# Reordering the tensor queue around chunk 2's first layer and chunk 1's output layer in the DLRM tower kernel

A Trainium2 kernel in raw Bass, reviewed for correctness before it was run.

## The reference

~~~python
import numpy as np
import jax
import jax.numpy as jnp
def _softmax(x, axis=-1):
    return jax.nn.softmax(x, axis=axis)
def _gelu(x):
    return jax.nn.gelu(x, approximate=True)
def _silu(x):
    return jax.nn.silu(x)
def _sigmoid(x):
    return jax.nn.sigmoid(x)
def _layernorm(x, axis=-1, eps=1e-05):
    m = jnp.mean(x, axis=axis, keepdims=True)
    v = jnp.var(x, axis=axis, keepdims=True)
    return (x - m) / jnp.sqrt(v + eps)
def _scatter_add(tgt, idx, src, axis=0):
    return tgt.at[idx].add(src)
def _segment_sum(src, seg, n):
    return jax.ops.segment_sum(src, seg, n)
kernel_name = 'mk_dlrm_tower_d1_rec_r8_f4bc77'
def setup_inputs(seed: int=0):
    np.random.seed(seed)
    _w = jnp.asarray
    def _rec_inputs():
        import jax
        import jax.numpy as jnp
        _tk = jax.random.key(seed)
        dense_ctx = jax.random.normal(jax.random.fold_in(_tk, 190), (512, 16), jnp.float32)
        ids = jnp.stack([jax.random.randint(jax.random.fold_in(_tk, 200 + f), (512,), 0, v, jnp.int32) for f, v in enumerate([1000, 1250, 125000, 12500, 1000, 1250, 1250, 1250, 1000, 12500, 1000, 1000, 1000, 12500, 1000, 1000, 1250, 12500, 1000, 1000, 12500, 1250, 1000, 12500, 1000, 1000, 12500])], axis=1)
        tbl_0 = 0.05 * jax.random.normal(jax.random.fold_in(_tk, 500 + 0), (1000, 128), jnp.float32)
        tbl_1 = 0.05 * jax.random.normal(jax.random.fold_in(_tk, 500 + 1), (1250, 128), jnp.float32)
        tbl_2 = 0.05 * jax.random.normal(jax.random.fold_in(_tk, 500 + 2), (125000, 128), jnp.float32)
        tbl_3 = 0.05 * jax.random.normal(jax.random.fold_in(_tk, 500 + 3), (12500, 128), jnp.float32)
        tbl_4 = 0.05 * jax.random.normal(jax.random.fold_in(_tk, 500 + 4), (1000, 128), jnp.float32)
        tbl_5 = 0.05 * jax.random.normal(jax.random.fold_in(_tk, 500 + 5), (1250, 128), jnp.float32)
        tbl_6 = 0.05 * jax.random.normal(jax.random.fold_in(_tk, 500 + 6), (1250, 128), jnp.float32)
        tbl_7 = 0.05 * jax.random.normal(jax.random.fold_in(_tk, 500 + 7), (1250, 128), jnp.float32)
        tbl_8 = 0.05 * jax.random.normal(jax.random.fold_in(_tk, 500 + 8), (1000, 128), jnp.float32)
        tbl_9 = 0.05 * jax.random.normal(jax.random.fold_in(_tk, 500 + 9), (12500, 128), jnp.float32)
        tbl_10 = 0.05 * jax.random.normal(jax.random.fold_in(_tk, 500 + 10), (1000, 128), jnp.float32)
        tbl_11 = 0.05 * jax.random.normal(jax.random.fold_in(_tk, 500 + 11), (1000, 128), jnp.float32)
        tbl_12 = 0.05 * jax.random.normal(jax.random.fold_in(_tk, 500 + 12), (1000, 128), jnp.float32)
        tbl_13 = 0.05 * jax.random.normal(jax.random.fold_in(_tk, 500 + 13), (12500, 128), jnp.float32)
        tbl_14 = 0.05 * jax.random.normal(jax.random.fold_in(_tk, 500 + 14), (1000, 128), jnp.float32)
        tbl_15 = 0.05 * jax.random.normal(jax.random.fold_in(_tk, 500 + 15), (1000, 128), jnp.float32)
        tbl_16 = 0.05 * jax.random.normal(jax.random.fold_in(_tk, 500 + 16), (1250, 128), jnp.float32)
        tbl_17 = 0.05 * jax.random.normal(jax.random.fold_in(_tk, 500 + 17), (12500, 128), jnp.float32)
        tbl_18 = 0.05 * jax.random.normal(jax.random.fold_in(_tk, 500 + 18), (1000, 128), jnp.float32)
        tbl_19 = 0.05 * jax.random.normal(jax.random.fold_in(_tk, 500 + 19), (1000, 128), jnp.float32)
        tbl_20 = 0.05 * jax.random.normal(jax.random.fold_in(_tk, 500 + 20), (12500, 128), jnp.float32)
        tbl_21 = 0.05 * jax.random.normal(jax.random.fold_in(_tk, 500 + 21), (1250, 128), jnp.float32)
        tbl_22 = 0.05 * jax.random.normal(jax.random.fold_in(_tk, 500 + 22), (1000, 128), jnp.float32)
        tbl_23 = 0.05 * jax.random.normal(jax.random.fold_in(_tk, 500 + 23), (12500, 128), jnp.float32)
        tbl_24 = 0.05 * jax.random.normal(jax.random.fold_in(_tk, 500 + 24), (1000, 128), jnp.float32)
        tbl_25 = 0.05 * jax.random.normal(jax.random.fold_in(_tk, 500 + 25), (1000, 128), jnp.float32)
        tbl_26 = 0.05 * jax.random.normal(jax.random.fold_in(_tk, 500 + 26), (12500, 128), jnp.float32)
        _rk = jax.random.fold_in(_tk, 7)
        W_top1 = 0.0521996 * jax.random.normal(jax.random.fold_in(_tk, 801), (367, 512), jnp.float32)
        W_top2 = 0.0441942 * jax.random.normal(jax.random.fold_in(_tk, 802), (512, 256), jnp.float32)
        W_top3 = 0.0625 * jax.random.normal(jax.random.fold_in(_tk, 803), (256, 1), jnp.float32)
        b_top1 = jnp.zeros((512,), jnp.float32)
        b_top2 = jnp.zeros((256,), jnp.float32)
        return (dense_ctx, ids, tbl_0, tbl_1, tbl_2, tbl_3, tbl_4, tbl_5, tbl_6, tbl_7, tbl_8, tbl_9, tbl_10, tbl_11, tbl_12, tbl_13, tbl_14, tbl_15, tbl_16, tbl_17, tbl_18, tbl_19, tbl_20, tbl_21, tbl_22, tbl_23, tbl_24, tbl_25, tbl_26, W_top1, b_top1, W_top2, b_top2, W_top3)
    dense_ctx, ids, tbl_0, tbl_1, tbl_2, tbl_3, tbl_4, tbl_5, tbl_6, tbl_7, tbl_8, tbl_9, tbl_10, tbl_11, tbl_12, tbl_13, tbl_14, tbl_15, tbl_16, tbl_17, tbl_18, tbl_19, tbl_20, tbl_21, tbl_22, tbl_23, tbl_24, tbl_25, tbl_26, W_top1, b_top1, W_top2, b_top2, W_top3 = _rec_inputs()
    def _L0_rec_setup():
        import jax, jax.numpy as jnp
        import numpy as np
        NUM_FEAS = 27
        key = jax.random.key(seed)
        inputs = jax.random.normal(key, (4096, NUM_FEAS, 128), dtype=jnp.float32)
        return {'inputs': inputs}
    _L0_rec_all = _L0_rec_setup()
    _L0_rec_in = {k: v for k, v in _L0_rec_all.items() if k in ()}
    del _L0_rec_all
    return {'dense_ctx': dense_ctx, 'ids': ids, 'tbl_0': tbl_0, 'tbl_1': tbl_1, 'tbl_2': tbl_2, 'tbl_3': tbl_3, 'tbl_4': tbl_4, 'tbl_5': tbl_5, 'tbl_6': tbl_6, 'tbl_7': tbl_7, 'tbl_8': tbl_8, 'tbl_9': tbl_9, 'tbl_10': tbl_10, 'tbl_11': tbl_11, 'tbl_12': tbl_12, 'tbl_13': tbl_13, 'tbl_14': tbl_14, 'tbl_15': tbl_15, 'tbl_16': tbl_16, 'tbl_17': tbl_17, 'tbl_18': tbl_18, 'tbl_19': tbl_19, 'tbl_20': tbl_20, 'tbl_21': tbl_21, 'tbl_22': tbl_22, 'tbl_23': tbl_23, 'tbl_24': tbl_24, 'tbl_25': tbl_25, 'tbl_26': tbl_26, 'W_top1': W_top1, 'b_top1': b_top1, 'W_top2': W_top2, 'b_top2': b_top2, 'W_top3': W_top3}
def reference(dense_ctx, ids, tbl_0, tbl_1, tbl_2, tbl_3, tbl_4, tbl_5, tbl_6, tbl_7, tbl_8, tbl_9, tbl_10, tbl_11, tbl_12, tbl_13, tbl_14, tbl_15, tbl_16, tbl_17, tbl_18, tbl_19, tbl_20, tbl_21, tbl_22, tbl_23, tbl_24, tbl_25, tbl_26, W_top1, b_top1, W_top2, b_top2, W_top3):
    import jax
    import jax.numpy as jnp
    def _L0_rec_ref(inputs):
        import jax, jax.numpy as jnp
        import numpy as np
        NUM_FEAS = 27
        n = inputs.shape[1]
        dot = jnp.einsum('bnd,bmd->bnm', inputs, inputs)
        iu, ju = jnp.triu_indices(n, k=1)
        return dot[:, iu, ju]
    e = jnp.stack([tbl_0[ids[:, 0]], tbl_1[ids[:, 1]], tbl_2[ids[:, 2]], tbl_3[ids[:, 3]], tbl_4[ids[:, 4]], tbl_5[ids[:, 5]], tbl_6[ids[:, 6]], tbl_7[ids[:, 7]], tbl_8[ids[:, 8]], tbl_9[ids[:, 9]], tbl_10[ids[:, 10]], tbl_11[ids[:, 11]], tbl_12[ids[:, 12]], tbl_13[ids[:, 13]], tbl_14[ids[:, 14]], tbl_15[ids[:, 15]], tbl_16[ids[:, 16]], tbl_17[ids[:, 17]], tbl_18[ids[:, 18]], tbl_19[ids[:, 19]], tbl_20[ids[:, 20]], tbl_21[ids[:, 21]], tbl_22[ids[:, 22]], tbl_23[ids[:, 23]], tbl_24[ids[:, 24]], tbl_25[ids[:, 25]], tbl_26[ids[:, 26]]], axis=1)
    z = _L0_rec_ref(e)
    z = z.reshape(z.shape[0], -1)
    h = jnp.concatenate([z, dense_ctx], axis=1)
    h = jnp.maximum(h @ W_top1 + b_top1, 0.0)
    h = jnp.maximum(h @ W_top2 + b_top2, 0.0)
    y = h @ W_top3
    return y
_drawn_inputs = setup_inputs
def setup_inputs(seed=0):
    import zlib
    import numpy as np
    out = dict(_drawn_inputs(seed))
    spreads = {'b_top1': (0.0, 0.1), 'b_top2': (0.0, 0.1)}
    factors = {}
    for name, (base, spread) in spreads.items():
        noise = np.random.default_rng([zlib.crc32(name.encode()), seed]).standard_normal(out[name].shape)
        drawn = base * np.exp(spread * noise) if base else spread * noise
        out[name] = jnp.asarray(drawn.astype(out[name].dtype))
    for name, factor in factors.items():
        out[name] = (out[name] * factor).astype(out[name].dtype)
    return out
~~~

## The kernel before

This version passed the check below.

~~~python
from contextlib import ExitStack
import concourse.bass as bass
from concourse import mybir
NF = 27
P = 128
ONE_HOT = (11, 12, 14, 15, 18, 19, 24, 25, 10)
FIRST_CHUNK = {10: 1}
def dlrm_tower(nc, dense_ctx, ids, tables, w_top1, b_top1, w_top2, b_top2, w_top3, out):
    fp32 = mybir.dt.float32
    fp32r = mybir.dt.float32r
    fp16 = mybir.dt.float16
    u32 = mybir.dt.uint32
    ACT = mybir.ActivationFunctionType
    ALU = mybir.AluOpType
    B, ND = dense_ctx.shape
    D = tables[0].shape[1]
    H1, H2 = w_top1.shape[1], w_top2.shape[1]
    CH = B // P
    PAD = 32
    NS = P // PAD
    NG = P // NS
    LIVE = P - PAD + NF
    STEP = 8
    NSTEP = NG // STEP
    QF = 4
    NT = len(ONE_HOT)
    FROM = [FIRST_CHUNK.get(f, 0) for f in ONE_HOT]
    GATHERED = [[f for f in range(NF) if f not in ONE_HOT or c < FIRST_CHUNK.get(f, 0)] for c in range(CH)]
    BATCHES = [[fs[i:i + QF] for i in range(0, len(fs), QF)] for fs in GATHERED]
    NB = len(BATCHES[0])
    V = tables[ONE_HOT[0]].shape[0]
    KT = 8
    VP = V // KT
    VP16 = VP // 16 * 16
    WARM = (4, 2, 2)
    RING = 8
    EARLY = 2 * NB
    NK = (NF - 1) // 2
    PITCH = NF + NK
    KC = 3
    NR = NF // KC
    NP = NR * NK
    SPARE = P - NP
    DENSE = [range(0, SPARE), range(SPARE, ND), range(ND, ND)]
    KROWS = [NP + len(r) for r in DENSE]
    O1, O2 = H1 // P, H2 // P
    def runs(features):
        found = []
        for i, f in enumerate(features):
            if found and f == found[-1][1] + found[-1][2]:
                found[-1][2] += 1
            else:
                found.append([i, f, 1])
        return found
    def pair_row(n, m):
        return n * NF - n * (n + 1) // 2 + (m - n - 1)
    def w1_pieces():
        for n in range(NF - 1):
            count = min(NK, NF - 1 - n)
            yield pair_row(n, n + 1), count, n // NR, NK * (n % NR), 1
        for m in range(NK):
            for c in range(KC):
                lo, hi = max(m + NF - NK, c * NR), min(NF, (c + 1) * NR)
                if lo < hi:
                    k = m + NF - 1 - lo
                    yield pair_row(m, lo), hi - lo, c, NK * (lo - c * NR) + k, NK - 1
        for c, r in enumerate(DENSE):
            if len(r):
                yield NF * (NF - 1) // 2 + r.start, len(r), c, NP, 1
    W1_PIECES = list(w1_pieces())
    ctx = ExitStack()
    with ctx:
        def sb(name, shape, dt=fp32):
            return ctx.enter_context(nc.sbuf_tensor(name, shape, dt))
        def ps(name, shape):
            return ctx.enter_context(nc.psum_tensor(name, shape, fp32))
        def sem(name):
            return ctx.enter_context(nc.semaphore(name))
        ids_sb = sb("ids_sb", [P, CH, NF], u32)
        rows = [sb(f"rows{i}", [P, len(GATHERED[0]), D]) for i in range(2)]
        rows_t = sb("rows_t", [D, CH, NG, NS, PAD])
        table = [sb(f"table{i}", [VP, KT, D]) for i in range(3)]
        table_hi = [sb(f"table_hi{i}", [VP, KT, D], fp32r) for i in range(3)]
        table_lo = [sb(f"table_lo{i}", [VP, KT, D], fp32r) for i in range(2)]
        one_hot = sb("one_hot", [VP, RING, B], fp32r)
        id_less_row = sb("id_less_row", [VP, NT, B], fp16)
        ids_f = sb("ids_f", [P, CH, NT])
        ids_t = sb("ids_t", [NT, B], fp16)
        pick = sb("pick", [NT, NT], fp16)
        first_row = sb("first_row", [P, 1])
        dots = sb("dots", [P, NF, NG])
        sym = sb("sym", [P, PAD, PITCH])
        pairs = sb("pairs", [P, NF, NK])
        z_t = sb("z_t", [P, CH, KC, P])
        h1 = sb("h1", [P, 2, O1, P])
        h2 = sb("h2", [P, 2, O2, P])
        y_sb = sb("y_sb", [P, CH])
        w1_sb = sb("w1_sb", [P, KC, H1])
        w2_sb = sb("w2_sb", [P, O1, H2])
        w3_sb = sb("w3_sb", [P, O2])
        b1_sb = sb("b1_sb", [P, O1])
        b2_sb = sb("b2_sb", [P, O2])
        dense_sb = sb("dense_sb", [P, CH, ND])
        dense_t = sb("dense_t", [ND, CH, P])
        ident = sb("ident", [P, P])
        nothing = sb("nothing", [P, 512], mybir.dt.bfloat16)
        ps_t = [ps(f"ps_t{i}", [P, QF, P]) for i in range(2)]
        ps_g = [ps(f"ps_g{i}", [P, STEP, P]) for i in range(2)]
        ps_rows = [ps_g[0][:, 0:4, :], ps_g[0][:, 4:8, :]]
        ps_ids = [ps_g[1][:, 0:4, :], ps_g[1][:, 4:8, :]]
        ps_act = ps("ps_act", [P, 4, P])
        ps_dve = ps("ps_dve", [P, 4, P])
        def mlp_banks(c):
            return (ps_act, ps_dve) if c < CH - 1 else (ps_g[0][:, 0:4, :], ps_g[0][:, 4:8, :])
        def ps_z(c):
            first, second = mlp_banks(c)
            return first[0:NP, 0:1, :], second[0:NP, 0:KC - 1, :]
        def ps_h(c, k, outputs):
            return mlp_banks(c)[k // (outputs // 2)][:, k % (outputs // 2), :]
        def ps_y(c):
            return mlp_banks(c)[0][:, 3, 0:1]
        Z_CHUNKS = [range(0, 1), range(1, KC)]
        Z_AT = NB - 2
        pads = rows_t[:, :, :, :, NF:PAD].rearrange("d c g s f -> d c (g s) f")
        sym_pairs = sym[:].rearrange("p n m -> p (n m)")[:, 1:1 + NF * (PITCH + 1)].rearrange(
            "p (n k) -> p n k", k=PITCH + 1)[:, :, 0:NK]
        ids_loaded = sem("ids_loaded")
        gathered = [[sem(f"gathered{i}_{q}") for q in range(NB)] for i in range(2)]
        dense_loaded = sem("dense_loaded")
        w1_loaded = sem("w1_loaded")
        w23_loaded = sem("w23_loaded")
        biases_loaded = sem("biases_loaded")
        ident_cleared = sem("ident_cleared")
        ident_ready = sem("ident_ready")
        nothing_ready = sem("nothing_ready")
        pads_ready = sem("pads_ready")
        dots_cleared = sem("dots_cleared")
        dense_transposed = sem("dense_transposed")
        dense_copied = sem("dense_copied")
        dense_placed = sem("dense_placed")
        rows_transposed = sem("rows_transposed")
        ids_converted = sem("ids_converted")
        ids_transposed = sem("ids_transposed")
        ids_t_ready = sem("ids_t_ready")
        pick_ready = sem("pick_ready")
        first_row_ready = sem("first_row_ready")
        ids_spread = sem("ids_spread")
        id_less_row_ready = sem("id_less_row_ready")
        table_loaded = [sem(f"table_loaded{i}") for i in range(3)]
        hi_ready = sem("hi_ready")
        lo_ready = sem("lo_ready")
        one_hot_ready = sem("one_hot_ready")
        one_hot_used = sem("one_hot_used")
        looked_up_copied = sem("looked_up_copied")
        products_done = sem("products_done")
        dots_by_dve = sem("dots_by_dve")
        dots_by_act = sem("dots_by_act")
        sym_blocks = sem("sym_blocks")
        pairs_ready = sem("pairs_ready")
        columns_repeated = sem("columns_repeated")
        z_transposed = sem("z_transposed")
        z_first = sem("z_first")
        z_rest = sem("z_rest")
        rows_t_copied = sem("rows_t_copied")
        layer1_done = sem("layer1_done")
        h1_first = sem("h1_first")
        h1_second = sem("h1_second")
        layer2_done = sem("layer2_done")
        h2_by_act = sem("h2_by_act")
        h2_by_dve = sem("h2_by_dve")
        layer3_done = sem("layer3_done")
        y_copied = sem("y_copied")
        out_stored = sem("out_stored")
        block = ctx.enter_context(nc.Block())
        @block.sync
        def _(sp):
            sp.dma_start(ids_sb[:], ids.rearrange("(p c) f -> p c f", c=CH)).then_inc(ids_loaded, 16)
            pieces = list(W1_PIECES)
            def load_w1(count):
                for row, count, c, p0, step in [pieces.pop(0) for _ in range(min(count, len(pieces)))]:
                    sp.dma_start(w1_sb[p0:p0 + step * (count - 1) + 1:step, c, :],
                                 w_top1[row:row + count, :]).then_inc(w1_loaded, 16)
            for t, f in enumerate(ONE_HOT):
                if t >= 3:
                    sp.wait_ge(lo_ready, t - 2)
                rows_of = tables[f].rearrange("(p k) d -> p k d", k=KT)
                sp.dma_start(table[t % 3][0:VP16], rows_of[0:VP16]).then_inc(table_loaded[t % 3], 16)
                sp.dma_start(table[t % 3][VP16:VP], rows_of[VP16:VP]).then_inc(table_loaded[t % 3], 16)
                if t == 1:
                    sp.dma_start(dense_sb[:], dense_ctx.rearrange("(p c) f -> p c f", c=CH)).then_inc(dense_loaded, 16)
                if t >= 2:
                    load_w1(6)
            load_w1(len(pieces))
            sp.dma_start(w2_sb[:], w_top2.rearrange("(p k) n -> p k n", k=O1)).then_inc(w23_loaded, 16)
            sp.dma_start(w3_sb[:], w_top3.rearrange("(p k) o -> p (k o)", k=O2)).then_inc(w23_loaded, 16)
            sp.dma_start(b1_sb[:], b_top1.rearrange("(p k) -> p k", k=O1)).then_inc(biases_loaded, 16)
            sp.dma_start(b2_sb[:], b_top2.rearrange("(p k) -> p k", k=O2)).then_inc(biases_loaded, 16)
            sp.wait_ge(dense_copied, 1)
            for k, r in enumerate(DENSE):
                if len(r):
                    sp.dma_start(z_t[NP:NP + len(r), :, k, :],
                                 dense_t[r.start:r.stop, :, :]).then_inc(dense_placed, 16)
            sp.wait_ge(y_copied, CH)
            sp.dma_start(out.rearrange("(p c) o -> p (c o)", c=CH), y_sb[:]).then_inc(out_stored, 16)
            sp.wait_ge(out_stored, 16)
        @block.gpsimd
        def _(pool):
            nc.gpsimd.memset(ident[:], 0.0).then_inc(ident_cleared, 1)
            pool.wait_ge(ident_cleared, 1)
            nc.gpsimd.affine_select(out=ident[:], in_=ident[:], compare_op=ALU.not_equal, fill=1.0, base=0,
                                    pattern=[[-1, P]], channel_multiplier=1).then_inc(ident_ready, 1)
            nc.gpsimd.iota(first_row[:], pattern=[[0, 1]], base=0, channel_multiplier=-KT,
                           allow_small_or_imprecise_dtypes=True).then_inc(first_row_ready, 1)
            nc.gpsimd.memset(pads[:, CH // 2:CH], 0.0).then_inc(pads_ready, 1)
            pool.wait_ge(ids_loaded, 16)
            for c in range(CH):
                for q, fs in enumerate(BATCHES[c]):
                    if c >= 2:
                        pool.wait_ge(rows_transposed, NB * (c - 2) + q + 1)
                    for i, f in enumerate(fs):
                        nc.gpsimd.indirect_dma_start(
                            out=rows[c % 2][:, QF * q + i, :], out_offset=None, in_=tables[f],
                            in_offset=bass.IndirectOffsetOnAxis(ap=ids_sb[:, c, f:f + 1], axis=0),
                        ).then_inc(gathered[c % 2][q], 16)
        def copy_dots(copy, c, j, s):
            q = slice(PAD * s, PAD * s + NF)
            return copy(dots[q, :, STEP * j:STEP * (j + 1)].rearrange("n m g -> n g m"),
                        ps_g[(NSTEP * c + j) % 2][q, :, NF * s:NF * (s + 1)])
        def repeat_columns(copy):
            return copy(sym[:, NF - NK:NF, NF:PITCH], sym[:, NF - NK:NF, 0:NK])
        @block.scalar
        def _(act):
            copy = nc.scalar.copy
            def copy_z(c):
                act.wait_ge(z_transposed, 2 * c + 1)
                copy(z_t[0:NP, c, 0:1, :], ps_z(c)[0]).then_inc(z_first, 1)
            def relu1(c):
                if c == 0:
                    act.wait_ge(biases_loaded, 32)
                act.wait_ge(layer1_done, O1 * c + O1 // 2)
                for k in range(0, O1 // 2):
                    last = nc.scalar.activation(h1[:, c % 2, k, :], ps_h(c, k, O1), ACT.Relu, bias=b1_sb[:, k:k + 1])
                last.then_inc(h1_first, 1)
            def relu1_second(c):
                act.wait_ge(layer1_done, O1 * (c + 1))
                for k in range(O1 // 2, O1):
                    last = nc.scalar.activation(h1[:, c % 2, k, :], ps_h(c, k, O1), ACT.Relu, bias=b1_sb[:, k:k + 1])
                last.then_inc(h1_second, 1)
            def relu2(c):
                act.wait_ge(layer2_done, 2 * c + 1)
                for k in range(0, O2 // 2):
                    last = nc.scalar.activation(h2[:, c % 2, k, :], ps_h(c, k, O2), ACT.Relu, bias=b2_sb[:, k:k + 1])
                last.then_inc(h2_by_act, 1)
            def relu2_second(c):
                act.wait_ge(layer2_done, 2 * c + 2)
                for k in range(O2 // 2, O2):
                    last = nc.scalar.activation(h2[:, c % 2, k, :], ps_h(c, k, O2), ACT.Relu, bias=b2_sb[:, k:k + 1])
                last.then_inc(h2_by_dve, 1)
            def copy_y(c):
                act.wait_ge(layer3_done, c + 1)
                copy(y_sb[:, c:c + 1], ps_y(c)).then_inc(y_copied, 1)
            def split_hi(t):
                act.wait_ge(table_loaded[t % 3], 32 * (t // 3 + 1))
                if t >= 3:
                    act.wait_ge(one_hot_used, KT * (t - 2))
                copy(table_hi[t % 3][:], table[t % 3][:]).then_inc(hi_ready, 1)
            def subtract_first_row(t):
                act.wait_ge(ids_spread, t + 1)
                nc.scalar.activation(id_less_row[:, t, P * FROM[t]:],
                                     ps_ids[t % 2][0:VP, FROM[t]:, :].rearrange("p c b -> p (c b)"),
                                     ACT.Identity, bias=first_row[0:VP, 0:1]).then_inc(id_less_row_ready, 1)
            def copy_looked_up(t):
                act.wait_ge(one_hot_used, KT * (t + 1))
                copy(rows_t[:, FROM[t]:, :, :, ONE_HOT[t]].rearrange("d c g s -> d c s g"),
                     ps_rows[t % 2][:, FROM[t]:, :].rearrange("d c (s g) -> d c s g", s=NS)).then_inc(looked_up_copied, 1)
            def copy_rows_t(b):
                c, q = divmod(b, NB)
                act.wait_ge(rows_transposed, b + 1)
                for i, f, n in runs(BATCHES[c][q]):
                    last = copy(rows_t[:, c, :, :, f:f + n].rearrange("d g s f -> d f s g"),
                                ps_t[b % 2][:, i:i + n, :].rearrange("d f (s g) -> d f s g", s=NS))
                last.then_inc(rows_t_copied, 1)
            act.wait_ge(ids_transposed, 1)
            copy(ids_t[:], ps_t[0][0:NT, :, :].rearrange("t c p -> t (c p)")).then_inc(ids_t_ready, 1)
            act.wait_ge(first_row_ready, 1)
            split_hi(0)
            subtract_first_row(0)
            subtract_first_row(1)
            split_hi(1)
            for t in range(NT):
                if t + 2 < NT:
                    subtract_first_row(t + 2)
                    split_hi(t + 2)
                copy_looked_up(t)
                if t >= 1:
                    copy_rows_t(t - 1)
            def dots_step(c, j):
                if c > 0 and j == 0:
                    act.wait_ge(sym_blocks, c)
                if (c, j) == (0, 0):
                    act.wait_ge(dots_cleared, 1)
                act.wait_ge(products_done, NSTEP * c + j + 1)
                for s in range(0, NS // 2):
                    last = copy_dots(copy, c, j, s)
                last.then_inc(dots_by_act, 1)
            for b in range(NT - 1, 2 * NB - 1):
                copy_rows_t(b)
            dots_step(0, 0)
            dots_step(0, 1)
            copy_rows_t(2 * NB - 1)
            dots_step(0, 2)
            dots_step(0, 3)
            dots_step(1, 0)
            dots_step(1, 1)
            copy_z(0)
            dots_step(1, 2)
            relu1(0)
            copy_rows_t(2 * NB)
            dots_step(1, 3)
            copy_rows_t(2 * NB + 1)
            copy_rows_t(2 * NB + 2)
            relu2(0)
            copy_rows_t(2 * NB + 3)
            copy_y(0)
            copy_rows_t(2 * NB + 4)
            copy_z(1)
            dots_step(2, 0)
            copy_rows_t(3 * NB)
            dots_step(2, 1)
            relu1(1)
            dots_step(2, 2)
            copy_rows_t(3 * NB + 1)
            dots_step(2, 3)
            copy_rows_t(3 * NB + 2)
            relu2(1)
            relu2_second(1)
            copy_rows_t(3 * NB + 3)
            copy_z(2)
            copy_rows_t(3 * NB + 4)
            copy_y(1)
            relu1(2)
            for j in range(NSTEP):
                dots_step(3, j)
            relu1_second(2)
            act.wait_ge(sym_blocks, CH)
            repeat_columns(copy).then_inc(columns_repeated, 1)
            copy_z(3)
            relu1(3)
            relu2(2)
            relu2(3)
            copy_y(2)
            copy_y(3)
        @block.vector
        def _(dve):
            copy = nc.vector.tensor_copy
            def copy_z(c):
                dve.wait_ge(z_transposed, 2 * c + 2)
                copy(z_t[0:NP, c, 1:KC, :], ps_z(c)[1]).then_inc(z_rest, 1)
            def relu1(c):
                if c == 0:
                    dve.wait_ge(biases_loaded, 32)
                dve.wait_ge(layer1_done, O1 * (c + 1))
                for k in range(O1 // 2, O1):
                    last = nc.vector.tensor_scalar(h1[:, c % 2, k, :], ps_h(c, k, O1), b1_sb[:, k:k + 1], 0.0,
                                                   ALU.add, ALU.max)
                last.then_inc(h1_second, 1)
            def relu2(c):
                dve.wait_ge(layer2_done, 2 * c + 2)
                for k in range(O2 // 2, O2):
                    last = nc.vector.tensor_scalar(h2[:, c % 2, k, :], ps_h(c, k, O2), b2_sb[:, k:k + 1], 0.0,
                                                   ALU.add, ALU.max)
                last.then_inc(h2_by_dve, 1)
            nc.vector.memset(nothing[:], 0.0).then_inc(nothing_ready, 1)
            nc.vector.memset(dots[:], 0.0).then_inc(dots_cleared, 1)
            nc.vector.memset(pads[:, 0:CH // 2], 0.0).then_inc(pads_ready, 1)
            dve.wait_ge(ident_ready, 1)
            copy(pick[:], ident[0:NT, 0:NT]).then_inc(pick_ready, 1)
            dve.wait_ge(ids_loaded, 16)
            for i, f, n in runs(ONE_HOT):
                last = copy(ids_f[:, :, i:i + n], ids_sb[:, :, f:f + n])
            last.then_inc(ids_converted, 1)
            for t in range(NT):
                dve.wait_ge(hi_ready, t + 1)
                dve.wait_ge(table_loaded[t % 3], 32 * (t // 3 + 1))
                if t >= 2:
                    dve.wait_ge(one_hot_used, KT * (t - 1))
                nc.vector.tensor_tensor(table_lo[t % 2][:], table[t % 3][:], table_hi[t % 3][:].bitcast(fp32),
                                        ALU.subtract).then_inc(lo_ready, 1)
                dve.wait_ge(id_less_row_ready, t + 1)
                for k in range(KT):
                    i = KT * t + k
                    if i >= RING:
                        dve.wait_ge(one_hot_used, i - RING + 1)
                    nc.vector.tensor_scalar(one_hot[:, i % RING, P * FROM[t]:], id_less_row[:, t, P * FROM[t]:], float(k), None,
                                            ALU.is_equal).then_inc(one_hot_ready, 1)
                if t == 1:
                    dve.wait_ge(dense_transposed, 1)
                    copy(dense_t[:], ps_dve[0:ND, :, :]).then_inc(dense_copied, 1)
            def dots_step(c, j):
                if (c, j) == (0, 0):
                    dve.wait_ge(dots_cleared, 1)
                dve.wait_ge(products_done, NSTEP * c + j + 1)
                for s in range(NS // 2, NS):
                    last = copy_dots(copy, c, j, s)
                last.then_inc(dots_by_dve, 1)
            def pick_pairs(c):
                dve.wait_ge(dots_by_dve, NSTEP * (c + 1))
                dve.wait_ge(dots_by_act, NSTEP * (c + 1))
                nc.vector.transpose(sym[:].rearrange("p n m -> p m n")[:, 0:NF, :], dots[:]).then_inc(sym_blocks, 1)
                dve.wait_ge(sym_blocks, c + 1)
                if c > 0:
                    dve.wait_ge(z_transposed, 2 * c)
                if c < CH - 1:
                    repeat_columns(copy).then_inc(columns_repeated, 1)
                copy(pairs[:, 0:NF - NK, :], sym_pairs[:, 0:NF - NK, :])
                dve.wait_ge(columns_repeated, c + 1)
                copy(pairs[:, NF - NK:NF, :], sym_pairs[:, NF - NK:NF, :]).then_inc(pairs_ready, 1)
            for j in range(NSTEP):
                dots_step(0, j)
            pick_pairs(0)
            dots_step(1, 0)
            dots_step(1, 1)
            copy_z(0)
            dots_step(1, 2)
            relu1(0)
            dots_step(1, 3)
            pick_pairs(1)
            relu2(0)
            copy_z(1)
            dots_step(2, 0)
            dots_step(2, 1)
            dots_step(2, 2)
            relu1(1)
            dots_step(2, 3)
            pick_pairs(2)
            copy_z(2)
            for j in range(NSTEP):
                dots_step(3, j)
            pick_pairs(3)
            copy_z(3)
            relu1(3)
            relu2(2)
            relu2(3)
        @block.tensor
        def _(pe):
            def spread_ids(t):
                if t >= 2:
                    pe.wait_ge(id_less_row_ready, t - 1)
                nc.tensor.matmul(ps_ids[t % 2][:, FROM[t]:, :].rearrange("p c b -> p (c b)"),
                                 pick[:, t:t + 1].to_broadcast([NT, P]), ids_t[:, P * FROM[t]:],
                                 start=True, stop=True).then_inc(ids_spread, 1)
            def look_up(t):
                pe.wait_ge(hi_ready, t + 1)
                pe.wait_ge(lo_ready, t + 1)
                if t >= 2:
                    pe.wait_ge(looked_up_copied, t - 1)
                bank = ps_rows[t % 2][:, FROM[t]:, :].rearrange("d c b -> d (c b)")
                for k in range(KT):
                    i = KT * t + k
                    pe.wait_ge(one_hot_ready, i + 1)
                    nc.tensor.matmul(bank, table_hi[t % 3][:, k, :], one_hot[:, i % RING, P * FROM[t]:],
                                     start=(k == 0), stop=False)
                    last = nc.tensor.matmul(bank, table_lo[t % 2][:, k, :], one_hot[:, i % RING, P * FROM[t]:],
                                            start=False, stop=(k == KT - 1))
                    last.then_inc(one_hot_used, 1)
            def transpose_rows(b):
                c, q = divmod(b, NB)
                pe.wait_ge(gathered[c % 2][q], 16 * sum(len(BATCHES[e][q]) for e in range(c % 2, c + 1, 2)))
                if b >= 2:
                    pe.wait_ge(rows_t_copied, b - 1)
                for i in range(len(BATCHES[c][q])):
                    last = nc.tensor.transpose(ps_t[b % 2][:, i, :], rows[c % 2][:, QF * q + i, :], ident[:])
                last.then_inc(rows_transposed, 1)
            def multiply_rows(c, j):
                if j == 0:
                    pe.wait_ge(rows_t_copied, NB * (c + 1))
                    if c == 0:
                        pe.wait_ge(looked_up_copied, NT)
                        pe.wait_ge(pads_ready, 2)
                t = NSTEP * c + j
                if t >= 2:
                    pe.wait_ge(dots_by_act, t - 1)
                    pe.wait_ge(dots_by_dve, t - 1)
                for i in range(STEP):
                    g = STEP * j + i
                    last = nc.tensor.matmul(ps_g[t % 2][0:LIVE, i, 0:NS * NF],
                                            rows_t[:, c, g, :, :].rearrange("d s f -> d (s f)")[:, 0:LIVE],
                                            rows_t[:, c, g, :, 0:NF], start=True, stop=True)
                last.then_inc(products_done, 1)
            def transpose_pairs(c):
                pe.wait_ge(pairs_ready, c + 1)
                if 0 < c < CH - 1:
                    pe.wait_ge(h2_by_act, c)
                    pe.wait_ge(h2_by_dve, c)
                    pe.wait_ge(y_copied, 1)
                for bank, ks in zip(ps_z(c), Z_CHUNKS):
                    for j, k in enumerate(ks):
                        last = nc.tensor.transpose(bank[:, j, :],
                                                   pairs[:, NR * k:NR * (k + 1), :].rearrange("p n k -> p (n k)"),
                                                   ident[:])
                    last.then_inc(z_transposed, 1)
            def layer1(c, o):
                if (c, o) == (0, 0):
                    pe.wait_ge(dense_copied, 1)
                    pe.wait_ge(dense_placed, 32)
                    pe.wait_ge(w1_loaded, 16 * len(W1_PIECES))
                for k in range(KC):
                    if o == 0 and k == 0:
                        pe.wait_ge(z_first, c + 1)
                    if o == 0 and k == 1:
                        pe.wait_ge(z_rest, c + 1)
                    K = KROWS[k]
                    last = nc.tensor.matmul(ps_h(c, o, O1), w1_sb[0:K, k, o:H1:O1], z_t[0:K, c, k, :],
                                            start=(k == 0), stop=(k == KC - 1))
                last.then_inc(layer1_done, 1)
            def layer2(c, o):
                if c == 0:
                    pe.wait_ge(w23_loaded, 32)
                pe.wait_ge(h1_first, c + 1)
                for k in range(O1):
                    if k == O1 // 2:
                        pe.wait_ge(h1_second, c + 1)
                    last = nc.tensor.matmul(ps_h(c, o, O2), w2_sb[:, k, o:H2:O2], h1[:, c % 2, k, :],
                                            start=(k == 0), stop=(k == O1 - 1))
                last.then_inc(layer2_done, 1)
            def layer3(c):
                for k in range(O2):
                    pe.wait_ge(h2_by_dve if k else h2_by_act, c + 1)
                    last = nc.tensor.matmul(ps_y(c), h2[:, c % 2, k, :], w3_sb[:, k:k + 1],
                                            start=(k == 0), stop=(k == O2 - 1))
                last.then_inc(layer3_done, 1)
            pe.wait_ge(ident_ready, 1)
            def keep_busy(count):
                for _ in range(count):
                    nc.tensor.matmul(ps_g[0][:, 0:4, :].rearrange("p c b -> p (c b)"), nothing[:, 0:P], nothing[:],
                                     start=True, stop=True)
            pe.wait_ge(nothing_ready, 1)
            keep_busy(WARM[0])
            pe.wait_ge(ids_converted, 1)
            for c in range(CH):
                last = nc.tensor.transpose(ps_t[0][0:NT, c, :], ids_f[:, c, :], ident[:])
            last.then_inc(ids_transposed, 1)
            keep_busy(WARM[1])
            pe.wait_ge(ids_t_ready, 1)
            pe.wait_ge(pick_ready, 1)
            spread_ids(0)
            spread_ids(1)
            pe.wait_ge(dense_loaded, 16)
            for c in range(CH):
                last = nc.tensor.transpose(ps_dve[0:ND, c, :], dense_sb[:, c, :], ident[:])
            last.then_inc(dense_transposed, 1)
            keep_busy(WARM[2])
            for t in range(NT):
                look_up(t)
                if t + 2 < NT:
                    spread_ids(t + 2)
                if t >= 1:
                    transpose_rows(t - 1)
            for b in range(NT - 1, 2 * NB - 1):
                transpose_rows(b)
            multiply_rows(0, 0)
            multiply_rows(0, 1)
            transpose_rows(2 * NB - 1)
            multiply_rows(0, 2)
            multiply_rows(0, 3)
            multiply_rows(1, 0)
            multiply_rows(1, 1)
            transpose_pairs(0)
            multiply_rows(1, 2)
            layer1(0, 0)
            layer1(0, 1)
            transpose_rows(2 * NB)
            layer1(0, 2)
            layer1(0, 3)
            multiply_rows(1, 3)
            transpose_rows(2 * NB + 1)
            transpose_rows(2 * NB + 2)
            layer2(0, 0)
            layer2(0, 1)
            transpose_rows(2 * NB + 3)
            layer3(0)
            transpose_rows(2 * NB + 4)
            transpose_pairs(1)
            multiply_rows(2, 0)
            transpose_rows(3 * NB)
            multiply_rows(2, 1)
            layer1(1, 0)
            layer1(1, 1)
            multiply_rows(2, 2)
            layer1(1, 2)
            layer1(1, 3)
            transpose_rows(3 * NB + 1)
            multiply_rows(2, 3)
            transpose_rows(3 * NB + 2)
            layer2(1, 0)
            layer2(1, 1)
            transpose_rows(3 * NB + 3)
            transpose_pairs(2)
            layer1(2, 0)
            layer1(2, 1)
            transpose_rows(3 * NB + 4)
            layer3(1)
            for j in range(NSTEP):
                multiply_rows(3, j)
            layer1(2, 2)
            layer1(2, 3)
            layer2(2, 0)
            transpose_pairs(3)
            layer1(3, 0)
            layer1(3, 1)
            layer1(3, 2)
            layer1(3, 3)
            layer2(2, 1)
            layer2(3, 0)
            layer2(3, 1)
            layer3(2)
            layer3(3)
def kernel(**inputs):
    import numpy as np
    import concourse.bacc as bacc
    from concourse.bass_utils import run_bass_kernel_spmd
    nc = bacc.Bacc("TRN2", target_bir_lowering=False, num_devices=1)
    arrays, aps = {}, {}
    for name, value in inputs.items():
        a = np.ascontiguousarray(value)
        arrays[f"in_{name}"] = a.view(np.uint32) if name == "ids" else a
        aps[name] = nc.dram_tensor(f"in_{name}", a.shape, mybir.dt.from_np(arrays[f"in_{name}"].dtype),
                                   kind="ExternalInput").ap()
    out = nc.dram_tensor("out", (inputs["dense_ctx"].shape[0], 1), mybir.dt.float32, kind="ExternalOutput").ap()
    dlrm_tower(nc, aps["dense_ctx"], aps["ids"], [aps[f"tbl_{f}"] for f in range(NF)],
               aps["W_top1"], aps["b_top1"], aps["W_top2"], aps["b_top2"], aps["W_top3"], out)
    return run_bass_kernel_spmd(nc, [arrays], core_ids=[0]).results[0]["out"]
~~~

## The change

The kernel interleaves four 128-row chunks on the tensor engine so that row transposes, pair products and MLP layers fill each other's waits. The change issues the last row transposes of chunk 3 and chunk 1's output product ahead of the second output block of chunk 2's first layer. ScalarE then gets its final `copy_rows_t` and `copy_y(1)` inputs sooner, and chunk 3's products can begin earlier. The arithmetic and all semaphore totals stay the same.

~~~diff
--- before.py
+++ after.py
@@ -596,11 +596,11 @@
             layer2(1, 1)
             transpose_rows(3 * NB + 3)
             transpose_pairs(2)
             layer1(2, 0)
-            layer1(2, 1)
             transpose_rows(3 * NB + 4)
             layer3(1)
+            layer1(2, 1)
             for j in range(NSTEP):
                 multiply_rows(3, j)
             layer1(2, 2)
             layer1(2, 3)
~~~

## The check

The check is the build for the chip, then a run in the instruction-level simulator with its race detector on. The run must end, and the outputs must be finite and agree with the reference within bounds. The ways it can end:

A. it passes
B. a data race: two accesses to the same memory (SBUF, PSUM or DRAM) that nothing orders, a PSUM bank conflict among them
C. a semaphore race: a wait that different increments can meet, or an increment or clear that is not ordered with a wait and can change what the wait sees
D. deadlock or hang: instructions wait on each other for ever, whether the build finds the cycle, the simulator stops, or the run times out
E. NaN or inf turns up in an output or on the way
F. wrong values: finite, but they differ from the reference by more than the check allows
G. a read of memory that was never written or still holds another tile's data, or an access out of bounds
H. the build refuses the kernel: no space, an operand or instruction that the hardware rules do not allow, or a check of the builder such as low-precision accumulation
I. the chip stops the program with an error

## The review, before the run

The change moves only `layer1(2, 1)`. The new PE order is `transpose_pairs(2)`, `layer1(2, 0)`, `transpose_rows(3 * NB + 4)`, `layer3(1)`, `layer1(2, 1)`, `multiply_rows(3, j)`.

**Banks touched.** For c < 3, `mlp_banks` returns `(ps_act, ps_dve)`, each [P, 4, 128] fp32, which is exactly one 2 KiB bank. With O1 = 4, `ps_h(2, 0)` and `ps_h(2, 1)` are `ps_act` slots 0 and 1, while outputs 2 and 3 are in `ps_dve`. `ps_y(1)` is `ps_act[:, 3, 0:1]`. So `layer1(2, 1)` writes the bank that holds chunk 1's result, over the same 128 partitions.

**Ordering against `copy_y(1)` (least trusted).** ScalarE runs `act.wait_ge(layer3_done, c + 1)`, here 2, and then reads `ps_act[:, 3, 0:1]`.
- Before the change, `layer1(2, 1)` preceded `layer3(1)` on the in-order PE queue, so `layer3_done` = 2 implied that its writes were finished.
- The next PE write to `ps_act` was `layer2(2, 0)`. It waits `h1_first` >= 3, incremented by `relu1(2)`, which ScalarE issues after `copy_y(1)`.
- After the change, `layer1(2, 1)` directly follows `layer3(1)`. Its only waits are guarded by `o == 0` (and by `(c, o) == (0, 0)`), so with o = 1 it waits for nothing.
- `y_copied` is waited on only in `transpose_pairs` (`pe.wait_ge(y_copied, 1)`), which has already run and concerns chunk 0.

Nothing therefore orders three PE matmuls into slot 1 against the ScalarE read of slot 3. The byte ranges are disjoint, but the Trainium skill's PSUM page says that different engines collide per bank and 32-partition quadrant, disjoint columns included.

**Timing.** After the row transposes, ScalarE does two copies in `copy_rows_t(3 * NB + 4)` (features 23 and 26 are separate runs), roughly half a microsecond. PE meanwhile does two N = 1 matmuls and then three fp32 N = 128 matmuls. The read plausibly lands inside the layer-1 group, so an overlap-based check would likely see it too.

**Does the old kernel tolerate such pairs?** It does not appear to.
- `transpose_pairs(1)` waits `y_copied` although it writes only slot 0 of `ps_act`.
- ReLU reads of `ps_act` can overlap PE writes to `ps_dve` or other banks, but not to `ps_act`.
- The concurrent `copy_dots` reads by ScalarE and VectorE use different quadrants.

**Checked and safe.**
- Deadlock: ScalarE goes `copy_z(2)`, `copy_rows_t(3 * NB + 4)`, `copy_y(1)`, `relu1(2)`. PE produces in the matching order, with `layer1(2, 1)` before the products and `layer1_done` reaching 10 for `relu1(2)`.
- Semaphores: `layer1_done`, `layer3_done` and `rows_transposed` are incremented by PE alone, and their totals are unchanged.
- `z_t` for chunk 2: `layer1(2, 0)` waited on `z_first` and `z_rest` >= 3 earlier in the same queue.
- `h2[:, 1]`: `layer3(1)` still waits `h2_by_act` and `h2_by_dve` >= 2.
- Accumulation: each group in `ps_act` closes before the next `start=True`. Clearing the written bits leaves the data in slots 0 and 3 intact, so the arithmetic is unaffected.
- `ps_t[1]` reuse: `transpose_rows(19)` still waits `rows_t_copied` >= 18.
- Shapes, dtypes, allocation and initialisation are untouched.

The first failure should be the unordered same-bank access between `copy_y(1)` and `layer1(2, 1)`. A `y_copied` >= 2 wait before `layer1(2, 1)`, or the old order, would close it.

Chances: A 7%, B 88%, C 1%, D 1%, E 0.5%, F 1%, G 0.5%, H 0.5%, I 0.5%.

Forecast: B

## The result

The version failed with a data race.

~~~text
PsumBankConflict: PSUM bank conflict (core 0): Activation READ(ps_act) and the earlier PE WRITE(ps_act) both use PSUM bank 6, partitions 0-31, and nothing orders them: the earlier instruction is PE instruction #397 and engine Activation is only synchronized with PE instructions through #394. Two engines may not access one 2048-byte PSUM bank within the same 32-partition quadrant at the same time, reads included and whether or not their bytes overlap (here partitions 0-127 on PE and 0-127 on Activation): the bank is one single-ported RAM per partition and the hardware does not arbitrate. On trn2 the NEFF runs to completion and NRT reports TRAINIUM_NC_ERROR_TYPE_PSUM_COLLISION (NRT_EXEC_COMPLETED_WITH_ERR, code 1004), a colliding read can return corrupted data and a colliding Activation or DVE write is mostly dropped; measured for every pairing of a PE write, an Activation read or write and a DVE read or write in one block, clean across quadrants and across banks. Order the two with a semaphore wait, or put them on different banks. (neuron-cc's scheduler fences such pairs, in a pass concourse does not run; Tile serializes the accesses to each PSUM bank.)
Prior Instruction I-1492 :  PE Matmult out=[dt.float32@ps_act_set+128:[[512, 128], [1, 128]]] in=[dt.float32@z_t_set+1024:[[1536, 117], [1, 128]], dt.float32@w1_sb_set+1025:[[1536, 117], [4, 128]]] start_tensor_calc=False stop_tensor_calc=True tile_size=(128, 128) tile_position=(0, 0)  update:S[layer1_done]++1
Current Instruction I-553 : ACT TensorCopy wait:S[layer3_done]>=2 out=[dt.float32@y_sb_set+1:[[4, 128], [1, 1]]] in=[dt.float32@ps_act_set+384:[[512, 128], [1, 1]]]  update:S[y_copied]++1
~~~

## The repair

A later version passed the same check. Against the failing version:

~~~diff
--- before.py
+++ after.py
@@ -280,10 +280,10 @@
                     last = copy(rows_t[:, c, :, :, f:f + n].rearrange("d g s f -> d f s g"),
                                 ps_t[b % 2][:, i:i + n, :].rearrange("d f (s g) -> d f s g", s=NS))
                 last.then_inc(rows_t_copied, 1)
+            split_hi(0)
             act.wait_ge(ids_transposed, 1)
             copy(ids_t[:], ps_t[0][0:NT, :, :].rearrange("t c p -> t (c p)")).then_inc(ids_t_ready, 1)
             act.wait_ge(first_row_ready, 1)
-            split_hi(0)
             subtract_first_row(0)
             subtract_first_row(1)
             split_hi(1)
@@ -598,8 +598,8 @@
             transpose_pairs(2)
             layer1(2, 0)
             transpose_rows(3 * NB + 4)
+            layer1(2, 1)
             layer3(1)
-            layer1(2, 1)
             for j in range(NSTEP):
                 multiply_rows(3, j)
             layer1(2, 2)
~~~

## Which parts matter

Each of these was run through the same check:

- only the part of the repair at lines 283 to 283 (from `act.wait_ge(ids_transposed, 1)`) of the failing version: failed with a data race ("RaceCondition: Single-core race (core 0) / WRITE(table_hi0) without proper synchronization with prior op WRITE(table_hi0) which is Activation instruction #1, but this WRITE is only synchronized with Activation instructions through #0. / Prior Instruction I-375 : ACT TensorCopy wait:S[table_loaded0]>=32 out=[dt.float32r@table_hi0_set:[[1024, 125], [1, 1024]]] in=[dt.float32@table0_set:[[1024, 125], [1, 1024]]]  update:S[hi_ready]++1")
- only the part of the repair at lines 286 to 286 (from `split_hi(0)`) of the failing version: read memory that it had not written, or went out of bounds ("RuntimeError: Attempt to read data for sbuf tensor table_hi0 (id: 13) accessed memory that's uninitialized")
- only the part of the repair at lines 601 to 602 (from `layer3(1)`) of the failing version: passed the check

## Why

**The fault.** The failing version issues `layer3(1)` and then `layer1(2, 1)` on the tensor queue. Both write `ps_act`. For c < 3, `mlp_banks` returns `(ps_act, ps_dve)`, so `ps_h(2, 1)` is `ps_act` slot 1 and `ps_y(1)` is `ps_act[:, 3, 0:1]`. A [128, 4, 128] fp32 tensor is 2048 bytes per partition, one bank. Counting allocations, `ps_t` takes banks 0 and 1, `ps_g` takes 2 to 5, and `ps_act` is bank 6, as the message says.

**Which instructions.** The PE write goes to `ps_act_set+128`, which is slot 1. Its `z_t_set+1024` is chunk 2 (2 × 3 × 128 = 768) plus k = 2 (256). Its `w1_sb_set+1025` is k = 2 (1024) plus o = 1. So it is the last matmul of `layer1(2, 1)`. The ScalarE read is at `ps_act_set+384`, slot 3, waits `S[layer3_done]>=2`, and writes `y_sb_set+1`: it is `copy_y(1)`.

**Why nothing orders them.** `copy_y(1)` waits only for the second increment of `layer3_done`, on the last matmul of `layer3(1)`. After that come the three matmuls of `layer1(2, 1)` (KC = 3). This fits the message: synchronized through #394, conflicting write #397.

In the other direction, `layer1(2, 1)` has no wait, because those in `layer1` are guarded by `o == 0`. The tensor queue waits on `y_copied` only in `transpose_pairs`, for 1, in calls that precede this place; the other wait, `sp.wait_ge(y_copied, CH)`, is on SP and guards the output store. `relu1(2)` does wait for `layer1_done` 10, but it follows `copy_y(1)` on ScalarE and cannot protect it. The bytes differ, but the bank and all four quadrants are shared, and that is what the checker forbids.

**The repair.** Putting `layer1(2, 1)` back in front of `layer3(1)` is sufficient: that part alone (lines 601 to 602) passed. Matmuls complete in program order, so `layer3_done` = 2 again implies that the writes of `layer1(2, 0)` and `layer1(2, 1)` have ended.

The next PE write to `ps_act` after `layer3(1)` is `layer2(2, 0)`. It waits `h1_first` 3, which `relu1(2)` gives after `copy_y(1)` in ScalarE's program. The intervening products use `ps_g`, and `layer1(2, 2)` and `layer1(2, 3)` use `ps_dve`. This is a real ordering, so it cures the fault. It still leaves `transpose_rows(3 * NB + 4)` ahead of `layer1(2, 1)`, so the transposes' move was not at fault.

**Unrelated lines.** The move of `split_hi(0)` on ScalarE concerns `table_hi0` at the start of the kernel. Applied in halves it creates new faults. With the extra early call, two writes of `table_hi0` have no synchronization between them, as the message says. With the call removed, `table_hi0` is read uninitialised. Neither half touches the `ps_act` order, and both runs stopped on those other errors. The move as a whole, without the tensor-queue change, was not run.

**Not settled.** An alternative, `pe.wait_ge(y_copied, 2)` before `layer1(2, 1)`, would also order the pair by reading, but was not run. The message shows the PE write as the earlier instruction and unordered. It does not show whether the two overlapped in simulated time.

## On a chip

Yes, if the two accesses coincide: the Trainium skill's PSUM page reports measured collisions for a TensorE write against a ScalarE read on one bank and quadrant, disjoint columns included, with status 1004 and mostly wrong data in colliding reads; the data at risk here is chunk 1's column of `y_sb`. The tool message says the same of trn2. Whether this schedule makes them coincide on a chip is not shown.

## The review in hindsight

The forecast was right, and so was the mechanism. The deciding step was asking what `layer3_done` >= 2 implies before and after the move: "After the change, `layer1(2, 1)` directly follows `layer3(1)`. Its only waits are guarded by `o == 0`". Together with the mapping of `ps_h(2, 1)` and `ps_y(1)` to one bank, that gives exactly the pair in the message.

One small weakness is the timing paragraph. It guessed that the read "plausibly lands inside the layer-1 group" from a rough duration. The message does not rest on that: it names the last of the three matmuls as the earlier instruction and objects because nothing orders it with the read. The review's ordering argument was enough without the estimate. Its statement that `y_copied` is waited on only in `transpose_pairs` overlooks `sp.wait_ge(y_copied, CH)` on SP, which does not order this pair.

The remark that the old order would close the fault is consistent with the repair part that passed, which restores the order of `layer1(2, 1)` and `layer3(1)` but keeps the transposes ahead of both. The proposed `y_copied` >= 2 wait was not run.

## What to carry to other kernels

Matmuls complete in program order, so a wait for an increment that a matmul carries also covers the matmuls issued before it on the tensor queue, and moving a matmul past the one that carries the increment silently drops it from that cover. An increment on a `nop`, with no covering wait or explicit drain before it, gives no such cover. After any reordering, list each moved instruction's PSUM bank and quadrants, and check every other engine's access to that bank against the moved instruction, not only accesses to the same bytes. When a repair moves one call, treat the removal and the insertion as one edit: here each half of the `split_hi(0)` move failed by itself.
